# A change to a kernel

A Trainium2 kernel in Tile. Each change is traced through the code before it is run; then its result is given, and at the end why.

## The reference

~~~python
import numpy as np
import jax
import jax.numpy as jnp
def _softmax(x, axis=-1):
    return jax.nn.softmax(x, axis=axis)
def _gelu(x):
    return jax.nn.gelu(x, approximate=True)
def _silu(x):
    return jax.nn.silu(x)
def _sigmoid(x):
    return jax.nn.sigmoid(x)
def _layernorm(x, axis=-1, eps=1e-05):
    m = jnp.mean(x, axis=axis, keepdims=True)
    v = jnp.var(x, axis=axis, keepdims=True)
    return (x - m) / jnp.sqrt(v + eps)
def _scatter_add(tgt, idx, src, axis=0):
    return tgt.at[idx].add(src)
def _segment_sum(src, seg, n):
    return jax.ops.segment_sum(src, seg, n)
kernel_name = 'mk_adaln_d1_jaxref_r4_f38356'
def setup_inputs(seed: int=0):
    np.random.seed(seed)
    _w = jnp.asarray
    def _L0_attn_setup():
        import jax, jax.numpy as jnp
        import numpy as np
        HEADS = 16
        DIM_HEAD = 64
        SCALE = DIM_HEAD ** (-0.5)
        key = jax.random.key(seed)
        k1, k2, k3 = jax.random.split(key, 3)
        B, N, D = (4, 1024, 256)
        inner = HEADS * DIM_HEAD
        x = jax.random.normal(k1, (B, N, D), dtype=jnp.float32)
        w_qkv = jax.random.normal(k2, (D, 3 * inner), dtype=jnp.float32) * D ** (-0.5)
        w_out = jax.random.normal(k3, (inner, D), dtype=jnp.float32) * inner ** (-0.5)
        b_out = jnp.zeros((D,), dtype=jnp.float32)
        return {'x': x, 'w_qkv': w_qkv, 'w_out': w_out, 'b_out': b_out}
    _L0_attn_in = _L0_attn_setup()
    def _L0_ffn_setup():
        import jax, jax.numpy as jnp
        import numpy as np
        B, S, F, E, K = (4, 256, 256, 8, 2)
        H = 4 * F
        key = jax.random.key(seed)
        ks = jax.random.split(key, 7)
        def xavier(k, shape):
            fan_in, fan_out = (shape[-2], shape[-1])
            scale = jnp.sqrt(6.0 / (fan_in + fan_out))
            return jax.random.uniform(k, shape, jnp.float32, -scale, scale)
        return {'x': jax.random.normal(ks[0], (B, S, F), jnp.float32), 'Wg': xavier(ks[1], (F, E)), 'bg': jnp.zeros((E,), jnp.float32), 'W1': xavier(ks[2], (E, F, H)), 'b1': jnp.zeros((E, H), jnp.float32), 'W2': xavier(ks[3], (E, H, F)), 'b2': jnp.zeros((E, F), jnp.float32)}
    _L0_ffn_in = _L0_ffn_setup()
    _L0_c = _w((lambda *s: np.random.randn(*s).astype(np.float32) * 0.05)(1, 256))
    _L0_wmod = _w((lambda *s: np.random.randn(*s).astype(np.float32) * 0.05)(256, 6 * 256) * 256 ** (-0.5))
    _d = {'L0_attn_x': _L0_attn_in['x'], 'L0_attn_w_qkv': _L0_attn_in['w_qkv'], 'L0_attn_w_out': _L0_attn_in['w_out'], 'L0_attn_b_out': _L0_attn_in['b_out'], 'L0_ffn_Wg': _L0_ffn_in['Wg'], 'L0_ffn_bg': _L0_ffn_in['bg'], 'L0_ffn_W1': _L0_ffn_in['W1'], 'L0_ffn_b1': _L0_ffn_in['b1'], 'L0_ffn_W2': _L0_ffn_in['W2'], 'L0_ffn_b2': _L0_ffn_in['b2'], 'L0_c': _L0_c, 'L0_wmod': _L0_wmod}
    _x0 = _d['L0_attn_x']
    _d['L0_attn_x'] = jax.random.normal(jax.random.fold_in(jax.random.key(seed), 1), (1, 4096, 256), dtype=_x0.dtype)
    del _x0
    return _d
def reference(L0_attn_x, L0_attn_w_qkv, L0_attn_w_out, L0_attn_b_out, L0_ffn_Wg, L0_ffn_bg, L0_ffn_W1, L0_ffn_b1, L0_ffn_W2, L0_ffn_b2, L0_c, L0_wmod):
    def _L0_attn_ref(x, w_qkv, w_out, b_out):
        import jax, jax.numpy as jnp
        import numpy as np
        HEADS = 16
        DIM_HEAD = 64
        SCALE = DIM_HEAD ** (-0.5)
        B, N, D = x.shape
        inner = HEADS * DIM_HEAD
        qkv = x @ w_qkv
        q, k, v = jnp.split(qkv, 3, axis=-1)
        def to_heads(t):
            return t.reshape(B, N, HEADS, DIM_HEAD).transpose(0, 2, 1, 3)
        q, k, v = (to_heads(q), to_heads(k), to_heads(v))
        q = jax.nn.softmax(q * SCALE, axis=-1)
        k = jax.nn.softmax(k, axis=-2)
        context = jnp.einsum('bhnd,bhne->bhde', q, k)
        out = jnp.einsum('bhde,bhnd->bhne', context, v)
        out = out.transpose(0, 2, 1, 3).reshape(B, N, inner)
        return out @ w_out + b_out
    def _L0_ffn_ref(x, Wg, bg, W1, b1, W2, b2):
        import jax, jax.numpy as jnp
        import numpy as np
        B, S, F, E, K = (4, 256, 256, 8, 2)
        H = 4 * F
        gate_probs = jax.nn.softmax(x @ Wg + bg, axis=-1)
        k = K
        _, top_idx = jax.lax.top_k(gate_probs, k)
        expert_mask = jax.nn.one_hot(top_idx, gate_probs.shape[-1], dtype=gate_probs.dtype).sum(-2)
        selected = gate_probs * expert_mask
        selected = selected / (selected.sum(-1, keepdims=True) + 1e-08)
        h = jax.nn.gelu(jnp.einsum('bsf,efh->bseh', x, W1) + b1)
        expert_out = jnp.einsum('bseh,ehf->bsef', h, W2) + b2[None, None]
        return jnp.einsum('bsef,bse->bsf', expert_out, selected)
    x = L0_attn_x
    mod = (_silu(L0_c) @ L0_wmod).reshape(L0_c.shape[0], 6, 1, -1)
    sa, ca, ga, sb, cb, gb = (mod[:, 0], mod[:, 1], mod[:, 2], mod[:, 3], mod[:, 4], mod[:, 5])
    ga = (2 * (ga >= 0) - 1) * jnp.maximum(jnp.abs(ga), 0.25)
    gb = (2 * (gb >= 0) - 1) * jnp.maximum(jnp.abs(gb), 0.25)
    h = _layernorm(x, axis=-1) * (1 + ca) + sa
    x = x + ga * _L0_attn_ref(h, L0_attn_w_qkv, L0_attn_w_out, L0_attn_b_out)
    h = _layernorm(x, axis=-1) * (1 + cb) + sb
    x = x + gb * _L0_ffn_ref(h, L0_ffn_Wg, L0_ffn_bg, L0_ffn_W1, L0_ffn_b1, L0_ffn_W2, L0_ffn_b2)
    return x
_drawn_inputs = setup_inputs
def setup_inputs(seed=0):
    import zlib
    import numpy as np
    out = dict(_drawn_inputs(seed))
    spreads = {'L0_attn_b_out': (0.0, 0.32),
     'L0_ffn_bg': (0.0, 0.504),
     'L0_ffn_b1': (0.0, 0.512),
     'L0_ffn_b2': (0.0, 0.417)}
    factors = {}
    for name, (base, spread) in spreads.items():
        noise = np.random.default_rng([zlib.crc32(name.encode()), seed]).standard_normal(out[name].shape)
        drawn = base * np.exp(spread * noise) if base else spread * noise
        out[name] = jnp.asarray(drawn.astype(out[name].dtype))
    for name, factor in factors.items():
        out[name] = (out[name] * factor).astype(out[name].dtype)
    return out
~~~

## The kernel

This version passes the check below. Parts that the changes do not touch are left out, as marked.

~~~python
from contextlib import ExitStack
from types import SimpleNamespace
import concourse.bass as bass
import concourse.tile as tile
from concourse import mybir
from concourse.masks import make_identity
from concourse._compat import with_exitstack
from concourse.ap import dram_disjoint_views
from concourse.bass import IndirectOffsetOnAxis, ds
FP = mybir.dt.float32
I32 = mybir.dt.int32
ENG = mybir.EngineType
AF = mybir.ActivationFunctionType
ALU = mybir.AluOpType
AX = mybir.AxisListType
P = 128
EPS = 1e-5
HEADS = 16
DH = 64
TPC = 4
BLK = 256
BT = BLK // P
class InOrder:
    def __init__(self, tc, engine):
        self.tc, self.engine, self.last = tc, engine, None
    def __getattr__(self, name):
        def call(*args, **kwargs):
            ins = getattr(self.engine, name)(*args, **kwargs)
            if self.last is not None:
# ... lines 30 to 32 left out
                self.tc.add_manual_dep(ins.ins, self.last.ins.name, order, reason="issue order")
# ... lines 34 to 53 left out
):
    nc = tc.nc
    dve, act, pool = (InOrder(tc, eng) for eng in (nc.vector, nc.scalar, nc.gpsimd))
    on = SimpleNamespace(pe=nc.tensor, dve=dve, act=nc.scalar, pool=nc.gpsimd, sp=nc.sync)
    _, N, D = x.shape
    INNER = HEADS * DH
    E, _, H = w1.shape
    KB = D // P
    HB = H // P
    PAIRS = HEADS // 2
    CH = TPC * P
    NCH = N // CH
    NT = N // P
    PPB = 4
# ... lines 68 to 80 stand in the diff
    ov = out[0].rearrange("(c p t) d -> c p t d", p=P, t=TPC)
    const = ctx.enter_context(tc.tile_pool(name="const", bufs=1))
    small = ctx.enter_context(tc.tile_pool(name="small", bufs=4))
    ident = const.tile([P, P], FP, tag="ident", name="ident")
# ... lines 85 to 90 left out
    xs = [const.tile([P, TPC, D], FP, tag=f"x{i}", name=f"x{i}") for i in range(NCH)]
    hT = [const.tile([P, KB, CH], FP, tag=f"hT{i}", name=f"hT{i}") for i in range(NCH)]
    mv = const.tile([P, NT, 2], FP, tag="mv", name="mv")
    rstd = const.tile([P, NT], FP, tag="rstd", name="rstd")
# ... lines 95 to 97 left out
    weff = const.tile([P, KB, D + E], FP, tag="weff", name="weff")
    gate_w = const.tile([P, KB, 32], FP, tag="gate_w", name="gate_w")
    gate_c = const.tile([P, 2, 1, E], FP, tag="gate_c", name="gate_c")
    raw = const.tile([P, NT, E], FP, tag="raw", name="raw")
# ... lines 102 to 108 stand in the diff
    nc.gpsimd.memset(before, 1.0)
    nc.gpsimd.affine_select(
        before, before, pattern=[[1, P]], compare_op=ALU.is_gt, fill=0.0, base=0, channel_multiplier=-1
# ... lines 112 to 114 left out
    PADS = 1
    pad = const.tile([P, 1, PADS, ROW], FP, tag="pad", name="pad")
# ... lines 117 to 119 left out
    for lo, hi, base, step in (
        (0, EARLY, 0, 1),
        (EARLY, EARLY + PAIRED, 0, BT),
        (EARLY + PAIRED, NB, BT * PAIRED, 1),
        (NB, NB + E, 0, 1),
    ):
# ... lines 126 to 128 left out
    unit_no, exp_no = nums[:, :NB], nums[:, NB:]
# ... lines 130 to 136 left out
    region = const.tile([P, 1, E], FP, tag="region", name="region")
    nc.vector.tensor_scalar(region[:, 0, :], exp_no, float(N), None, ALU.mult)
    def transpose_chunk(pool, tag: str, src, i: int, col_scale: int, col_shift: int, plain):
        for kb in range(KB):
# ... lines 141 to 157 left out
    with tc.tile_pool(name="attn", bufs=1) as attn, tc.tile_pool(
        name="ps_w", bufs=2, space=bass.MemoryType.PSUM
    ) as ps_w:
        KA = NT - NCH
# ... lines 162 to 188 left out
        spare = qs_t[2].rearrange("p q w -> p (q w)")
# ... lines 190 to 197 left out
        wv = ka[0:KB]
        wvT = [ka[2 + z].rearrange("p (q f) -> p q f", f=D) for z in range(2)]
# ... lines 200 to 206 left out
        for half in range(2):
# ... lines 208 to 222 left out
        pads_v = routed.rearrange("(z g p r) w -> z p g (r w)", p=P, r=PADS, g=8)
        for z in range(E * N // (8 * P * PADS)):
# ... lines 225 to 231 stand in the diff
                nc.tensor.matmul(
                    pw[:, half * 512 : (half + 1) * 512],
                    hT[i][:, kb, t * P : (t + 1) * P],
                    w[:, kb, half * 512 : (half + 1) * 512],
# ... lines 236 to 238 left out
        with tc.tile_pool(name="ps_t", bufs=4, space=bass.MemoryType.PSUM) as ps_t:
# ... lines 240 to 411 left out
        with tc.tile_pool(name="ps_c", bufs=1, space=bass.MemoryType.PSUM) as ps_c:
            groups = [list(range(q, min(q + PPB, PAIRS))) for q in range(0, PAIRS, PPB)]
            pctx = [
                ps_c.tile([P, PPB, HW], FP, tag=f"c{g}", name=f"pctx{g}")
# ... lines 416 to 421 left out
            for acc in pctx:
                nc.tensor.matmul(
                    acc, zeros[:, 0, :], zeros[:, :, :HW].to_broadcast([1, PPB, HW]),
                    start=True, stop=False,
# ... lines 426 to 431 stand in the diff
            def exponents(s: int):
                n = order[s]
                ek = k_tile(n)
                qs, qv = split(s)
# ... lines 436 to 446 left out
                act.activation(ek, ek, AF.Exp)
            def softmax(s: int):
                _, qv = split(s)
# ... lines 450 to 456 stand in the diff
                    for j, q in enumerate(pairs):
                        for h in range(2):
                            nc.tensor.matmul(
                                pctx[g][h * DH : (h + 1) * DH, j, :],
# ... lines 461 to 475 left out
            for s in range(NT + LAG):
                if s < NT:
# ... lines 478 to 504 stand in the diff
                nc.vector.reciprocal(zr[:, q0 : q0 + nq, :], pctx[g][:, :nq, DH:HW])
                for hh in range(2):
                    r = slice(hh * DH, (hh + 1) * DH)
# ... lines 508 to 524 left out
            for kb in range(KB):
                pw = ps_w.tile([P, D], FP, tag="w", name="pw")
                for q in range(PAIRS):
                    nc.tensor.matmul(
                        pw,
                        wvT[q // 4][:, q % 4, kb * P : (kb + 1) * P],
                        m_sb[q // 4][:, q % 4, :],
                        start=(q == 0),
                        stop=(q == PAIRS - 1),
# ... lines 534 to 546 stand in the diff
                ins.ins, other.ins, reason="the early blocks hold rows of the first chunks only"
            )
        mine.append(ins)
    residual_psum = ExitStack()
    ps_r = residual_psum.enter_context(
        tc.tile_pool(name="ps_r", bufs=3, space=bass.MemoryType.PSUM)
    )
    ps_s = residual_psum.enter_context(
# ... lines 555 to 574 stand in the diff
            for kb in range(KB):
                on.pe.transpose(
                    turned[:, fb, kb * P : (kb + 1) * P], weff[:, kb, fb * P : (fb + 1) * P], ident
# ... lines 578 to 580 left out
        def rest():
            pw = ps_s.tile([P, KB, E], FP, tag="s", name="pwg")
            for kb in range(KB):
                for fb in range(KB):
                    on.pe.matmul(
                        pw[:, kb, :], weff_t[:, fb, kb * P : (kb + 1) * P], gate_w[:, fb, :E],
                        start=(fb == 0), stop=(fb == KB - 1),
                    )
# ... lines 589 to 619 stand in the diff
        def variance(self):
            t = self.tiles
            on.dve.tensor_scalar(rstd[:, t], mv[:, t, 1], EPS, None, ALU.add)
# ... lines 623 to 642 stand in the diff
            self.n0, self.nt = chunks[0] * TPC, len(chunks) * TPC
            self.full = [P, self.nt, E]
        def per_token(self, name):
            return gate.tile([P, GT, 1], FP, tag=name, name=name)[:, : self.nt, :]
        def per_expert(self, name):
            return gate.tile([P, GT, E], FP, tag=name, name=name)[:, : self.nt, :]
        def first_greatest(self, hot, src, name):
            best = self.per_token(f"{name}_best")
            on.dve.tensor_reduce(best, src, AX.X, ALU.max)
            on.dve.tensor_tensor(hot, src, best.to_broadcast(self.full), ALU.is_equal)
# ... lines 653 to 672 stand in the diff
            self.prob = prob = self.per_expert("prob")
            on.dve.tensor_tensor(
                prob, raw[:, tiles, :], later[:, tiles, :] if added is None else added, ALU.add
            )
            on.dve.tensor_tensor(
                prob, prob, rstd[:, tiles].unsqueeze(2).to_broadcast(full), ALU.mult
            )
            on.dve.tensor_tensor(prob, prob, gate_c[:, 0].to_broadcast(full), ALU.add)
            top = self.per_token("top")
            on.dve.tensor_reduce(top, prob, AX.X, ALU.max)
            on.dve.tensor_tensor(prob, prob, top.to_broadcast(full), ALU.subtract)
        def power(self):
            on.act.activation(self.prob, self.prob, AF.Exp)
        def choose(self):
            full, prob = self.full, self.prob
            tot = self.per_token("tot")
# ... lines 689 to 699 stand in the diff
            self.first_greatest(self.hots[:, 1], rest, "hot2")
            self.both = self.per_expert("both")
            on.dve.tensor_tensor(self.both, self.hots[:, 0], self.hots[:, 1], ALU.add)
        def places(self):
            self.pp = psum_of("pp", GT, E)[:, : self.nt, :]
            on.pe.matmul(self.pp, before, self.both, start=True, stop=False)
            for t in range(self.nt - 1):
                on.pe.matmul(
                    self.pp[:, t + 1 :, :],
                    ones,
                    self.both[:, t : t + 1, :].to_broadcast([P, self.nt - 1 - t, E]),
                    start=False,
                    stop=False,
# ... lines 713 to 730 stand in the diff
            on.dve.tensor_tensor(seen[:, 0, :], seen[:, 0, :], self.here, ALU.add)
            of_hot = gate.tile([P, 2, GT, E], FP, tag="of_hot", name="of_hot")[:, :, :nt, :]
# ... lines 733 to 759 stand in the diff
        i = flat(f"{name}_i", dtype=I32)
        f = flat(f"{name}_f")
        on.dve.tensor_scalar(f, src, float(add), None, ALU.add)
        on.dve.tensor_copy(i, f)
        on.dve.tensor_scalar(i, i, shift, None, ALU.arith_shift_right)
        on.dve.tensor_copy(dst, i)
    def running(dst, src, name):
        wide = table.tile([P, E, E], FP, tag=f"{name}_w", name=f"{name}_w")
        on.dve.tensor_tensor(wide, src.unsqueeze(1).to_broadcast([P, E, E]), upto, ALU.mult)
        on.dve.tensor_reduce(dst, wide, AX.X, ALU.add)
    def counts(name):
        pn = psum_of(f"p{name}", 1, E)[:, 0, :]
        on.pe.matmul(pn, ones, seen[:, 0, :], start=True, stop=True)
# ... lines 773 to 779 stand in the diff
        def of(x):
            return x.unsqueeze(1).to_broadcast(wide)
        own = table.tile(wide, FP, tag=f"{name}_own", name=f"{name}_own")
        tmp = table.tile(wide, FP, tag=f"{name}_tmp", name=f"{name}_tmp")
        info = table.tile([P, 2, nb], FP, tag=f"{name}_info", name=f"{name}_info")
        on.dve.tensor_tensor(own, fb, of(lo), ALU.is_ge)
# ... lines 786 to 792 stand in the diff
        if kinds == 1:
            on.dve.tensor_copy(mine[:, b0 : b0 + nb, :], own)
        else:
            on.dve.tensor_tensor(
                mine[:, b0 : b0 + nb, :], own[:, :, :E], own[:, :, E:], ALU.add
            )
        of_expert = tmp[:, :, :E]
        on.dve.tensor_tensor(
            of_expert,
            mine[:, b0 : b0 + nb, :],
            exp_no.unsqueeze(1).to_broadcast([P, nb, E]),
            ALU.mult,
        )
        on.dve.tensor_reduce(info[:, 1, :], of_expert, AX.X, ALU.add)
        on.dve.tensor_copy(where[:, :, b0 : b0 + nb], info)
# ... lines 808 to 821 stand in the diff
        lo, hi, base = flat("lo2", 2 * E), flat("hi2", 2 * E), flat("base2", 2 * E)
        two, bottom = flat("two"), flat("bottom", 1)
        whole(units, cnt, 7, P - 1, "units")
        on.dve.tensor_tensor(units, units, taken[:, 0, :], ALU.subtract)
# ... lines 826 to 833 left out
        on.dve.tensor_tensor(lo[:, E:], hi[:, E:], single, ALU.subtract)
        on.dve.scalar_tensor_tensor(
            base[:, :E], taken[:, 0, :], float(P), region[:, 0, :], ALU.mult, ALU.add
        )
# ... lines 838 to 887 stand in the diff
            where[0:1, 0, b : b + 1], engines=[ENG.SP], min_val=0, max_val=E * N - nt * P,
            skip_runtime_bounds_check_because=IN_RANGE,
        )
        e = nc.values_load(
# ... lines 892 to 898 stand in the diff
        xg = xpool.tile([P, BT, ROW], FP, tag="xg", name="xg")
        ins = on.sp.dma_start(
            xg[:, :nt, :], routed[ds(first, nt * P), :].rearrange("(j p) w -> p j w", p=P)
# ... lines 902 to 908 stand in the diff
        return xg, w1_sb, b1_sb, w2_sb, b2_sb
    def prepare(b: int, xg):
        nt = tiles_of(b)
        xT = bpool.tile([P, KB, BLK], FP, tag="xT", name="xT")
        for kb in range(KB):
# ... lines 914 to 918 left out
            on.act.activation(
                xT[:, kb, : nt * P], pt[:, : nt * P], AF.Identity,
                bias=mod_sb[:, 2, kb : kb + 1], scale=mod_sb[:, 3, kb : kb + 1],
# ... lines 922 to 924 left out
        nt = tiles_of(b)
        who = npool.tile([P, BT], I32, tag="who", name="who")
# ... lines 927 to 936 left out
        rows = tiles_of(b) * P
# ... lines 938 to 952 left out
    def project(b: int, gl, w2_sb, b2_sb, who, gs):
        ys = []
        for j in range(tiles_of(b)):
            py = ps_b.tile([P, D], FP, tag="b", name="py")
            for hb in range(HB):
                on.pe.matmul(
                    py,
                    gl[:, hb, j * P : (j + 1) * P],
                    w2_sb[:, hb, :],
                    start=(hb == 0),
                    stop=(hb == HB - 1),
                )
# ... lines 965 to 976 stand in the diff
        done = []
        for j in range(len(ys)):
            ins = on.pool.indirect_dma_start(
                acc[:, j, :], None, out[0], IndirectOffsetOnAxis(ap=who[:, j : j + 1], axis=0),
# ... lines 981 to 986 stand in the diff
                out[0], IndirectOffsetOnAxis(ap=who[:, j : j + 1], axis=0), acc[:, j, :], None,
                bounds_check=N - 1, oob_is_err=False,
            )
            for i, other in done:
                if i != j:
                    tc.declare_no_dep(
# ... lines 993 to 998 stand in the diff
    def psum_of(name: str, *shape):
        if ps_a is None:
            return ps_s.tile([P, *shape], FP, tag="s", name=name)
        return ps_a.tile([P, *shape], FP, tag="a", name=name)
    def table_for(func):
        on.act.activation(spare, spare, func)
# ... lines 1005 to 1078 stand in the diff
    assert sorted(order_of) == list(range(NB))
    pending = None
    loads[1] = load(1)
    xT = prepare(0, loads[0][0])
    for s, b in enumerate(order_of):
        if s == EARLY:
            on.pe, on.dve, on.act, on.sp = nc.tensor, nc.vector, nc.scalar, nc.sync
        xg, w1_sb, b1_sb, w2_sb, b2_sb = loads.pop(b)
        if s + 2 < NB:
            loads[order_of[s + 2]] = load(order_of[s + 2])
        gl = hidden(b, xT, b1_sb, w1_sb)
        if s + 1 < NB:
            xT = prepare(order_of[s + 1], loads[order_of[s + 1]][0])
# ... lines 1092 to 1109 stand in the diff
]
_OUTS = [((1, 4096, 256), "float32")]
def kernel(**inputs):
# ... lines 1113 to 1119 left out
    for name in _INS:
        a = _np.ascontiguousarray(inputs[name])
        arrays[f"in_{name}_dram"] = a
        args.append(nc.dram_tensor(f"in_{name}_dram", a.shape, _mybir.dt.from_np(a.dtype), kind="ExternalInput").ap())
    for i, (shape, dtype) in enumerate(_OUTS):
        dt = _mybir.dt.from_np(_np.dtype(dtype))
        args.append(nc.dram_tensor(f"out_{i}_dram", shape, dt, kind="ExternalOutput").ap())
# ... lines 1127 to 1131 left out
~~~

## The check

Each version is built for the chip and then run in the instruction-level simulator with its race detector on. The run must end, and the outputs must be finite and agree with the reference within bounds. A version can fail by a data race, a semaphore race, a deadlock, NaN or inf, wrong values, a read of memory that it has not written, or a refusal by the build. The simulator fills memory that was never written with NaN and refuses most reads of bytes that still belong to an earlier tile. Tile gives a tile its slot at its first write; tiles of one tag take their slots in the order in which the code first writes them, while other ready work may be reordered; a deadlock over slots is found when the kernel is built.

## Change 1, to the kernel above

~~~diff
--- before.py
+++ after.py
@@ -68,13 +68,13 @@
     HW = DH + 1
     CW = 2 * HW
     SCALE = DH ** (-0.5)
-    FIRST = 2
-    EARLY = 9
+    FIRST = 3
+    EARLY = 5
     PAIRED = 27
     NB = EARLY + PAIRED + E
-    assert 2 * FIRST * CH - E * (P - 1) > (EARLY - 1) * P
-    assert 2 * N // P + E - 1 <= EARLY + 2 * PAIRED + E
-    GT = 2 * TPC
+    assert 2 * FIRST * CH - E * (BLK - 1) > (EARLY - 1) * BLK
+    assert 2 * N // P + E - 1 <= BT * (EARLY + PAIRED) + E
+    GT = 3 * TPC
     ROW = D + E + 8
     NOWHERE = 1 << 20
     xv = x[0].rearrange("(c p t) d -> c p t d", p=P, t=TPC)
@@ -102,7 +102,6 @@
     gab_bc = const.tile([P, D], FP, tag="gab_bc", name="gab_bc")
     bg_bc = const.tile([P, 1, E], FP, tag="bg_bc", name="bg_bc")
     routed = tc.dram_tile([E * N, ROW], FP, name="routed")
-    early_y = tc.dram_tile([(EARLY + 1) * P, D], FP, name="early_y")
     b1_d = tc.dram_tile([E, P, HB], FP, name="b1_d")
     b2_d = tc.dram_tile([E, D], FP, name="b2_d")
     before = const.tile([P, P], FP, tag="before", name="before")
@@ -225,7 +224,6 @@
             nc.sync.dma_start(
                 pads_v[z], pad.rearrange("p o r w -> p o (r w)").to_broadcast([P, 8, PADS * ROW])
             )
-        nc.sync.dma_start(early_y[EARLY * P :, :], pad[:, 0, 0, :D])
         def project_half(pw, n: int, half: int, w):
             i, t = divmod(n, TPC)
             for kb in range(KB):
@@ -426,6 +424,16 @@
                 )
             order = list(range(KA, NT)) + list(range(KA))
             LAG = 3
+            def turn_wv(q: int):
+                pv = ps_c.tile([P, 2, D], FP, tag="b", name="pv")
+                for j in range(2):
+                    for kb in range(KB):
+                        nc.tensor.transpose(
+                            pv[:, j, kb * P : (kb + 1) * P],
+                            wv[kb][:, (q + j) * P : (q + j + 1) * P],
+                            ident,
+                        )
+                nc.scalar.activation(wvT[q // 4][:, q % 4 : q % 4 + 2, :], pv, AF.Identity)
             def split(s: int):
                 qs = qs_t[s % NQ]
                 return qs, qs.rearrange("p q (h w) -> p q h w", w=HW)[:, :, :, :DH]
@@ -450,7 +458,7 @@
                 qsum = small.tile([P, PAIRS, 2, 1], FP, tag="qsum", name="qsum")
                 dve.tensor_reduce(qsum, qv, AX.X, ALU.add)
                 dve.reciprocal(qsum, qsum)
-                pool.tensor_tensor(qv, qv, qsum.to_broadcast([P, PAIRS, 2, DH]), ALU.mult)
+                (pool if s < NT - 2 else dve).tensor_tensor(qv, qv, qsum.to_broadcast([P, PAIRS, 2, DH]), ALU.mult)
             def add_context(s: int):
                 ek, qs = k_tile(order[s]), qs_t[s % NQ]
                 for g, pairs in enumerate(groups):
@@ -478,27 +486,16 @@
                     exponents(s)
                 if 1 <= s <= NT:
                     softmax(s - 1)
+                if s in (NT - 2, NT - 1, NT + 1, NT + 2):
+                    turn_wv({NT - 2: 0, NT - 1: 2, NT + 1: 4, NT + 2: 6}[s])
                 if s >= LAG:
                     add_context(s - LAG)
                     after_context(s - LAG)
-                    n = order[s - LAG]
-                    if n < KA and s % 2:
-                        i = n // 2
-                        if i < NCH:
-                            pool.tensor_tensor(
-                                xs[i], xs[i], gab_bc.unsqueeze(1).to_broadcast([P, TPC, D]), ALU.add
-                            )
-                    if n in (8, 10, 12, 14):
-                        q = n - 8
-                        pv = ps_c.tile([P, 2, D], FP, tag="b", name="pv")
-                        for j in range(2):
-                            for kb in range(KB):
-                                nc.tensor.transpose(
-                                    pv[:, j, kb * P : (kb + 1) * P],
-                                    wv[kb][:, (q + j) * P : (q + j + 1) * P],
-                                    ident,
-                                )
-                        nc.scalar.activation(wvT[q // 4][:, q % 4 : q % 4 + 2, :], pv, AF.Identity)
+                    i, rest = divmod(order[s - LAG], 3)
+                    if i < NCH and rest == 0:
+                        pool.tensor_tensor(
+                            xs[i], xs[i], gab_bc.unsqueeze(1).to_broadcast([P, TPC, D]), ALU.add
+                        )
             zr = small.tile([P, PAIRS, 1], FP, tag="zr", name="zr")
             for g, pairs in enumerate(groups):
                 nq, q0 = len(pairs), pairs[0]
@@ -534,13 +531,16 @@
                     )
                 nc.vector.tensor_tensor(weff[:, kb, :D], pw, ga_bc, ALU.mult)
     gate = ctx.enter_context(tc.tile_pool(name="gate", bufs=2))
+    rowpool = ctx.enter_context(tc.tile_pool(name="row", bufs=4))
     table = ctx.enter_context(tc.tile_pool(name="table", bufs=1))
-    wpool = ctx.enter_context(tc.tile_pool(name="experts", bufs=3))
+    w1_pool = ctx.enter_context(tc.tile_pool(name="w1", bufs=3))
+    w2_pool = ctx.enter_context(tc.tile_pool(name="w2", bufs=4))
     xpool = ctx.enter_context(tc.tile_pool(name="inputs", bufs=4))
     npool = ctx.enter_context(tc.tile_pool(name="numbers", bufs=10))
     bpool = ctx.enter_context(tc.tile_pool(name="block", bufs=2))
     lists = dram_disjoint_views(routed, 2 * NT)
     early_loads, later_sends = [], []
+    early_adds, later_stores = [], []
     def apart(ins, mine, others):
         for other in others:
             tc.declare_no_dep(
@@ -555,20 +555,19 @@
         tc.tile_pool(name="ps_s", bufs=2, space=bass.MemoryType.PSUM)
     )
     later = table.tile([P, NT, E], FP, tag="later", name="later")
-    def residual(i: int, cols: int):
-        pair = []
-        for t in range(TPC):
-            if t % 2 == 0:
-                pair.append(ps_r.tile([P, 2, 512], FP, tag="r", name="po"))
+    def residual(i: int, half: int, cols: int):
+        po = ps_r.tile([P, 2, 512], FP, tag="r", name="po")
+        for z in range(2):
+            t = 2 * half + z
             for kb in range(KB):
                 on.pe.matmul(
-                    pair[-1][:, t % 2, :cols],
+                    po[:, z, :cols],
                     hT[i][:, kb, t * P : (t + 1) * P],
                     weff[:, kb, :cols],
                     start=(kb == 0),
                     stop=(kb == KB - 1),
                 )
-        return pair
+        return po
     def attention_logits():
         turned = ps_s.tile([P, KB, D], FP, tag="s", name="turned")
         for fb in range(KB):
@@ -589,31 +588,35 @@
             on.dve.tensor_copy(weff[:, :, D:], pw)
         return rest
     def first_logits():
-        pl = ps_s.tile([P, FIRST * TPC, E], FP, tag="s", name="pl")
-        for n in range(FIRST * TPC):
-            i, t = divmod(n, TPC)
+        pl = ps_s.tile([P, TPC, E], FP, tag="s", name="pl")
+        for t in range(TPC):
             for kb in range(KB):
                 on.pe.matmul(
-                    pl[:, n, :], hT[i][:, kb, t * P : (t + 1) * P], weff[:, kb, D:],
+                    pl[:, t, :], hT[0][:, kb, t * P : (t + 1) * P], weff[:, kb, D:],
                     start=(kb == 0), stop=(kb == KB - 1),
                 )
         return pl
     def parked(i: int):
         return hT[i].rearrange("p kb (z d) -> p (kb z) d", d=D)
+    def keep_logits(i: int, half: int, po):
+        n = i * TPC + 2 * half
+        on.act.activation(later[:, n : n + 2, :], po[:, :, D : D + E], AF.Identity)
     def park(i: int):
-        for h, po in enumerate(residual(i, D + E)):
-            n = i * TPC + 2 * h
-            on.act.activation(parked(i)[:, 2 * h : 2 * h + 2, :], po[:, :, :D], AF.Identity)
-            on.act.activation(later[:, n : n + 2, :], po[:, :, D : D + E], AF.Identity)
-    def add(i: int, pair=None):
-        if pair is None:
-            on.dve.tensor_tensor(xs[i], xs[i], parked(i), ALU.add)
-        else:
-            for h, po in enumerate(pair):
-                two = xs[i][:, 2 * h : 2 * h + 2, :]
-                on.dve.tensor_tensor(two, two, po[:, :, :D], ALU.add)
+        for half in range(2):
+            po = residual(i, half, D + E)
+            on.act.activation(
+                parked(i)[:, 2 * half : 2 * half + 2, :], po[:, :, :D], AF.Identity
+            )
+            keep_logits(i, half, po)
+    def add_half(i: int, half: int, po):
+        two = xs[i][:, 2 * half : 2 * half + 2, :]
+        on.dve.tensor_tensor(two, two, po[:, :, :D], ALU.add)
+    def chunk_stats(i: int):
         for t in range(TPC):
             stats(i, t)
+    def add(i: int):
+        on.dve.tensor_tensor(xs[i], xs[i], parked(i), ALU.add)
+        chunk_stats(i)
     class Norm:
         def __init__(self, *chunks):
             self.tiles = slice(chunks[0] * TPC, (chunks[-1] + 1) * TPC)
@@ -623,20 +626,39 @@
         def root(self):
             t = self.tiles
             on.act.activation(rstd[:, t], rstd[:, t], AF.Sqrt)
+        def iterate(self):
+            v, y = mv[:, self.tiles, 1], rstd[:, self.tiles]
+            bits = [
+                table.tile([P, NT], I32, tag=f"bits{z}", name=f"bits{z}")[:, self.tiles]
+                for z in range(2)
+            ]
+            var, z = (x.bitcast(FP) for x in bits)
+            on.dve.tensor_scalar(var, v, EPS, None, ALU.add)
+            on.dve.tensor_scalar(bits[1], bits[0], 1, None, ALU.arith_shift_right)
+            on.dve.tensor_scalar(
+                y.bitcast(I32), bits[1], -1.0, float(0x5F3759DF), ALU.mult, ALU.add
+            )
+            for _ in range(4):
+                on.dve.tensor_tensor(z, y, y, ALU.mult)
+                on.dve.scalar_tensor_tensor(z, z, -0.5, var, ALU.mult, ALU.mult)
+                on.dve.scalar_tensor_tensor(y, z, 1.5, y, ALU.add, ALU.mult)
+            self.shifts()
         def finish(self):
             t = self.tiles
             on.dve.reciprocal(rstd[:, t], rstd[:, t])
+            self.shifts()
+        def shifts(self):
+            t = self.tiles
             on.dve.scalar_tensor_tensor(
                 shift[:, t], mv[:, t, 0], -1.0, rstd[:, t], ALU.mult, ALU.mult
             )
     shift = table.tile([P, NT], FP, tag="shift", name="shift")
     def store(i: int):
-        on.sp.dma_start(ov[i], xs[i])
+        ins = on.sp.dma_start(ov[i], xs[i])
+        if i >= FIRST:
+            apart(ins, later_stores, early_adds)
     seen = table.tile([P, 1, E], FP, tag="seen", name="seen")
     nc.vector.memset(seen, 0.0)
-    NF = FIRST * TPC
-    early_hots = table.tile([P, 2, NF, E], FP, tag="early_hots", name="early_hots")
-    early_dest = table.tile([P, 2, NF, 1], FP, tag="early_dest", name="early_dest")
     class Route:
         def __init__(self, *chunks):
             self.chunks = chunks
@@ -653,20 +675,22 @@
             on.dve.tensor_tensor(hot, hot, rank.to_broadcast(self.full), ALU.mult)
             on.dve.tensor_reduce(best, hot, AX.X, ALU.max)
             on.dve.tensor_tensor(hot, hot, best.to_broadcast(self.full), ALU.is_equal)
-        def rows(self):
-            self.row = gate.tile([P, GT, ROW], FP, tag="row", name="row")[:, : self.nt, :]
-            for c, i in enumerate(self.chunks):
-                rows = self.row[:, c * TPC : (c + 1) * TPC, :]
+        def begin_rows(self):
+            self.row = []
+            for i in self.chunks:
+                row = rowpool.tile([P, TPC, ROW], FP, tag="row", name="row")
                 on.pool.tensor_copy(
-                    rows[:, :, D + E :].bitcast(I32),
+                    row[:, :, D + E :].bitcast(I32),
                     token[:, i, :].unsqueeze(2).to_broadcast([P, TPC, ROW - D - E]),
                 )
-                for t in range(TPC):
-                    n = i * TPC + t
-                    on.act.activation(
-                        rows[:, t, :D], xs[i][:, t, :], AF.Identity,
-                        bias=shift[:, n : n + 1], scale=rstd[:, n : n + 1],
-                    )
+                self.row.append(row)
+        def rows(self, c: int = 0):
+            for t in range(TPC):
+                n = self.n0 + c * TPC + t
+                on.act.activation(
+                    self.row[c][:, t, :D], xs[self.chunks[c]][:, t, :], AF.Identity,
+                    bias=shift[:, n : n + 1], scale=rstd[:, n : n + 1],
+                )
         def distances(self, added=None):
             full = self.full
             tiles = slice(self.n0, self.n0 + self.nt)
@@ -689,11 +713,7 @@
             on.dve.tensor_reduce(tot, prob, AX.X, ALU.add)
             on.dve.reciprocal(tot, tot)
             on.dve.tensor_tensor(prob, prob, tot.to_broadcast(full), ALU.mult)
-            if self.n0 < FIRST * TPC:
-                self.hots = early_hots[:, :, self.n0 : self.n0 + self.nt, :]
-            else:
-                self.hots = gate.tile([P, 2, GT, E], FP, tag="hots", name="hots")
-                self.hots = self.hots[:, :, : self.nt, :]
+            self.hots = gate.tile([P, 2, GT, E], FP, tag="hots", name="hots")[:, :, : self.nt, :]
             self.first_greatest(self.hots[:, 0], prob, "hot1")
             rest = self.per_expert("rest")
             on.dve.scalar_tensor_tensor(rest, self.hots[:, 0], -4.0, prob, ALU.mult, ALU.add)
@@ -713,18 +733,23 @@
                 )
             on.pe.matmul(self.pp, ones, seen.to_broadcast(self.full), start=False, stop=True)
         def weigh(self):
-            sel = self.row[:, :, D : D + E]
+            sel = self.prob
             tot = self.per_token("tot2")
             on.dve.tensor_tensor(sel, self.prob, self.both, ALU.mult)
             on.dve.tensor_reduce(tot, sel, AX.X, ALU.add)
             on.dve.tensor_scalar(tot, tot, 1e-8, None, ALU.add)
             on.dve.reciprocal(tot, tot)
-            on.dve.tensor_tensor(sel, sel, tot.to_broadcast(self.full), ALU.mult)
+            for c, row in enumerate(self.row):
+                tiles = slice(c * TPC, (c + 1) * TPC)
+                on.dve.tensor_tensor(
+                    row[:, :, D : D + E], sel[:, tiles, :],
+                    tot[:, tiles, :].to_broadcast([P, TPC, E]), ALU.mult,
+                )
             self.here = gate.tile([P, E], FP, tag="here", name="here")
             on.dve.tensor_reduce(
                 self.here, self.both.rearrange("p t e -> p e t"), AX.X, ALU.add
             )
-        def send(self):
+        def aim(self):
             nt = self.nt
             place = self.per_expert("place")
             on.dve.tensor_tensor(place, self.pp, region.to_broadcast(self.full), ALU.add)
@@ -733,27 +758,29 @@
             on.dve.tensor_tensor(
                 of_hot, self.hots, place.unsqueeze(1).to_broadcast([P, 2, nt, E]), ALU.mult
             )
-            if self.n0 < FIRST * TPC:
-                dest = early_dest[:, :, self.n0 : self.n0 + nt, :]
-            else:
-                dest = gate.tile([P, 2, GT, 1], FP, tag="dest", name="dest")[:, :, :nt, :]
+            dest = gate.tile([P, 2, GT, 1], FP, tag="dest", name="dest")[:, :, :nt, :]
             on.dve.tensor_reduce(dest, of_hot, AX.X, ALU.add)
-            dest_i = gate.tile([P, 2, GT], I32, tag="dest_i", name="dest_i")[:, :, :nt]
-            on.dve.tensor_copy(dest_i, dest[:, :, :, 0])
-            for t in range(nt):
+            self.dest = gate.tile([P, 2, GT], I32, tag="dest_i", name="dest_i")[:, :, :nt]
+            on.dve.tensor_copy(self.dest, dest[:, :, :, 0])
+        def send(self):
+            for t in range(self.nt):
                 for k in range(2):
                     ins = on.pool.indirect_dma_start(
                         lists[(self.n0 + t) * 2 + k],
-                        IndirectOffsetOnAxis(ap=dest_i[:, k, t : t + 1], axis=0),
-                        self.row[:, t, :],
+                        IndirectOffsetOnAxis(ap=self.dest[:, k, t : t + 1], axis=0),
+                        self.row[t // TPC][:, t % TPC, :],
                         None,
                     )
                     if self.chunks[0] >= FIRST:
                         apart(ins, later_sends, early_loads)
+        def rest(self):
+            self.places()
+            self.weigh()
+            self.aim()
+            self.send()
     mine = table.tile([P, NB, E], FP, tag="mine", name="mine")
     where = table.tile([P, 2, NB], I32, tag="where", name="where")
     taken = table.tile([P, 1, E], FP, tag="taken", name="taken")
-    early_lo = table.tile([P, 1, E], FP, tag="early_lo", name="early_lo")
     def flat(name, n=E, dtype=FP):
         return table.tile([P, n], dtype, tag=name, name=name)
     def whole(dst, src, shift: int, add: int, name):
@@ -773,7 +800,7 @@
         cnt = flat(name)
         on.dve.tensor_copy(cnt, pn)
         return cnt
-    def lookup(b0: int, nb: int, first, lo, hi, base, kinds: int, name):
+    def lookup(b0: int, nb: int, first, lo, hi, base, rows: int, kinds: int, name):
         K = kinds * E
         wide = [P, nb, K]
         fb = first.unsqueeze(2).to_broadcast(wide)
@@ -786,7 +813,7 @@
         on.dve.tensor_tensor(tmp, fb, of(hi), ALU.is_lt)
         on.dve.tensor_tensor(own, own, tmp, ALU.mult)
         on.dve.tensor_tensor(tmp, fb, of(lo), ALU.subtract)
-        on.dve.tensor_scalar(tmp, tmp, float(P), None, ALU.mult)
+        on.dve.tensor_scalar(tmp, tmp, float(rows), None, ALU.mult)
         on.dve.tensor_tensor(tmp, tmp, of(base), ALU.add)
         on.dve.tensor_tensor(tmp, tmp, own, ALU.mult)
         on.dve.tensor_reduce(info[:, 0, :], tmp, AX.X, ALU.add)
@@ -808,14 +835,14 @@
     def early_table():
         cnt = counts("cnt1")
         nfull, lo, hi = flat("nfull"), flat("lo1"), flat("hi1")
-        whole(nfull, cnt, 7, 0, "nfull")
+        whole(nfull, cnt, 8, 0, "nfull")
         running(hi, nfull, "hi1")
         on.dve.tensor_tensor(lo, hi, nfull, ALU.subtract)
         on.dve.tensor_scalar(lo, lo, float(EARLY), None, ALU.min)
         on.dve.tensor_scalar(hi, hi, float(EARLY), None, ALU.min)
         on.dve.tensor_tensor(taken[:, 0, :], hi, lo, ALU.subtract)
-        on.dve.tensor_copy(early_lo[:, 0, :], lo)
-        lookup(0, EARLY, unit_no[:, :EARLY], lo, hi, region[:, 0, :], 1, "t1")
+        on.dve.tensor_scalar(taken[:, 0, :], taken[:, 0, :], float(BT), None, ALU.mult)
+        lookup(0, EARLY, unit_no[:, :EARLY], lo, hi, region[:, 0, :], BLK, 1, "t1")
     def late_table():
         cnt = counts("cnt2")
         units, pairs, single = flat("units"), flat("pairs"), flat("single")
@@ -838,50 +865,13 @@
         on.dve.scalar_tensor_tensor(
             base[:, E:], two, float(P), base[:, :E], ALU.mult, ALU.add
         )
-        lookup(EARLY, NB - EARLY, unit_no[:, EARLY:NB], lo, hi, base, 2, "t2")
-    early_i = table.tile([P, 2, NF], I32, tag="early_i", name="early_i")
-    def early_places():
-        full = [P, 2, NF, E]
-        wide = gate.tile(full, FP, tag="of_hot", name="early_w")
-        end, shift = (
-            table.tile([P, 2, NF, 1], FP, tag=f"early_{x}", name=f"early_{x}") for x in "es"
-        )
-        limit = table.tile([P, 1, E], FP, tag="limit", name="limit")
-        start = table.tile([P, 1, E], FP, tag="start", name="start")
-        on.dve.scalar_tensor_tensor(limit, taken, float(P), region, ALU.mult, ALU.add)
-        on.dve.scalar_tensor_tensor(start, early_lo, float(-P), region, ALU.mult, ALU.add)
-        for x, of in ((end, limit), (shift, start)):
-            on.dve.tensor_tensor(
-                wide, early_hots, of.unsqueeze(1).to_broadcast(full), ALU.mult
-            )
-            on.dve.tensor_reduce(x, wide, AX.X, ALU.add)
-        on.dve.tensor_tensor(end, early_dest, end, ALU.is_lt)
-        on.dve.tensor_tensor(shift, early_dest, shift, ALU.subtract)
-        on.dve.scalar_tensor_tensor(shift, shift, float(-EARLY * P), end, ALU.add, ALU.mult)
-        on.dve.tensor_scalar(shift, shift, float(EARLY * P), None, ALU.add)
-        on.dve.tensor_copy(early_i, shift[:, :, :, 0])
-    def early_got(c: int, k: int):
-        return parked(FIRST + 2 * c + k)
-    def early_gather(c: int, k: int):
-        for t in range(TPC):
-            on.pool.indirect_dma_start(
-                early_got(c, k)[:, t, :], None, early_y,
-                IndirectOffsetOnAxis(ap=early_i[:, k, c * TPC + t : c * TPC + t + 1], axis=0),
-            )
-    def early_sum(c: int):
-        on.pool.tensor_tensor(early_got(c, 0), early_got(c, 0), early_got(c, 1), ALU.add)
-    def early_add(c: int):
-        on.pool.dma_start(xs[c], ov[c])
-        on.pool.tensor_tensor(xs[c], xs[c], early_got(c, 0), ALU.add)
-        on.pool.dma_start(ov[c], xs[c])
+        lookup(EARLY, NB - EARLY, unit_no[:, EARLY:NB], lo, hi, base, P, 2, "t2")
     w1_v = w1.rearrange("e (kb p) h -> e p kb h", p=P)
     w2_v = w2.rearrange("e (hb p) f -> e p hb f", p=P)
     IN_RANGE = "the table holds rows and experts that exist"
-    accs = [table.tile([P, BT, D], FP, tag=f"acc{z}", name=f"acc{z}") for z in range(2)]
-    for acc in accs:
-        nc.gpsimd.memset(acc, 0.0)
+    accs = [parked(0)[:, BT * z : BT * (z + 1), :] for z in range(2)]
     def tiles_of(b: int):
-        return BT if EARLY <= b < EARLY + PAIRED else 1
+        return BT if b < EARLY + PAIRED else 1
     def load(b: int):
         nt = tiles_of(b)
         first = nc.values_load(
@@ -892,7 +882,7 @@
             where[0:1, 1, b : b + 1], engines=[ENG.SP], min_val=0, max_val=E - 1,
             skip_runtime_bounds_check_because=IN_RANGE,
         )
-        w1_sb = wpool.tile([P, KB, H], FP, tag="w1", name="w1_sb")
+        w1_sb = w1_pool.tile([P, KB, H], FP, tag="w1", name="w1_sb")
         on.sp.dma_start(w1_sb, w1_v[ds(e, 1)].squeeze(0))
         b1_sb = xpool.tile([P, HB], FP, tag="b1", name="b1_sb")
         on.sp.dma_start(b1_sb, b1_d[ds(e, 1)].squeeze(0))
@@ -902,7 +892,7 @@
         )
         if b < EARLY:
             apart(ins, early_loads, later_sends)
-        w2_sb = wpool.tile([P, HB, D], FP, tag="w2", name="w2_sb")
+        w2_sb = w2_pool.tile([P, HB, D], FP, tag="w2", name="w2_sb")
         on.sp.dma_start(w2_sb, w2_v[ds(e, 1)].squeeze(0))
         b2_sb = xpool.tile([P, D], FP, tag="b2", name="b2_sb")
         on.sp.dma_start(b2_sb, b2_d[ds(e, 1)].squeeze(0).partition_broadcast(P))
@@ -965,12 +955,10 @@
             y = xpool.tile([P, D], FP, tag=f"y{j}", name="y")
             on.dve.scalar_tensor_tensor(y, py, gs[:, j : j + 1], gb_bc, ALU.mult, ALU.mult)
             on.dve.scalar_tensor_tensor(y, b2_sb, gs[:, j : j + 1], y, ALU.mult, ALU.add)
-            if b < EARLY:
-                on.sp.dma_start(early_y[b * P : (b + 1) * P, :], y)
             ys.append(y)
         return ys
     n_added = 0
-    def add_to_out(ys, who):
+    def add_to_out(b: int, ys, who):
         nonlocal n_added
         acc = accs[n_added % len(accs)]
         n_added += 1
@@ -981,6 +969,8 @@
                 bounds_check=N - 1, oob_is_err=False,
             )
             done.append((j, ins))
+            if b < EARLY:
+                apart(ins, early_adds, later_stores)
         for j, y in enumerate(ys):
             on.pool.tensor_tensor(acc[:, j, :], acc[:, j, :], y, ALU.add)
             ins = on.pool.indirect_dma_start(
@@ -993,6 +983,8 @@
                         ins.ins, other.ins, reason="a token is at most once among an expert's rows"
                     )
             done.append((j, ins))
+            if b < EARLY:
+                apart(ins, early_adds, later_stores)
     on.pe, on.dve, on.act, on.pool, on.sp = (
         InOrder(tc, e) for e in (nc.tensor, nc.vector, nc.scalar, nc.gpsimd, nc.sync)
     )
@@ -1005,74 +997,69 @@
     spare = table.tile([P, 1], FP, tag="spare", name="spare")
     nc.vector.memset(spare, 1.0)
     ps_a = None
-    first, second = Route(0), Route(1)
-    n0, n1, n23, n47 = Norm(0), Norm(1), Norm(2, 3), Norm(4, 5, 6, 7)
+    routes = [Route(0), Route(1), Route(2), Route(3, 4), Route(5, 6, 7)]
+    norms = [Norm(*r.chunks) for r in routes]
     table_for(AF.Sqrt)
     more_columns = attention_logits()
-    po0 = residual(0, D)
-    more_columns()
-    po1 = residual(1, D)
-    add(0, po0)
-    n0.variance()
-    n0.root()
+    for half in range(2):
+        po = residual(0, half, D)
+        if half == 0:
+            more_columns()
+        add_half(0, half, po)
+    second = [residual(1, half, D + E) for half in range(2)]
     pl = first_logits()
-    add(1, po1)
-    n1.variance()
-    n1.root()
-    table_for(AF.Exp)
-    n0.finish()
-    n1.finish()
-    first.distances(pl[:, :TPC, :])
-    first.power()
-    first.rows()
-    second.distances(pl[:, TPC:, :])
-    second.power()
-    park(2)
-    second.rows()
-    first.choose()
-    first.places()
-    first.weigh()
-    first.send()
-    park(3)
-    second.choose()
-    second.places()
-    second.weigh()
-    second.send()
+    chunk_stats(0)
+    for i, (r, norm) in enumerate(zip(routes[:FIRST], norms)):
+        norm.variance()
+        norm.root()
+        table_for(AF.Exp)
+        norm.finish()
+        r.distances(pl if i == 0 else None)
+        r.begin_rows()
+        r.power()
+        r.rows()
+        if i == 0:
+            for half in range(2):
+                add_half(1, half, second[half])
+                keep_logits(1, half, second[half])
+        park(i + 2)
+        r.choose()
+        r.rest()
+        store(i)
+        if i == 0:
+            chunk_stats(1)
+        elif i == 1:
+            add(2)
     early_table()
-    for i in range(4, NCH):
+    for i in range(FIRST + 2, NCH):
         park(i)
     loads = {0: load(0)}
-    r23, r45, r67 = Route(2, 3), Route(4, 5), Route(6, 7)
-    add(2)
+    r34, norm = routes[3], norms[3]
     add(3)
-    n23.variance()
-    n23.root()
-    n23.finish()
+    add(4)
+    norm.variance()
+    norm.root()
     table_for(AF.Exp)
-    r23.distances()
-    r23.power()
-    r23.rows()
+    norm.finish()
+    r34.distances()
+    r34.begin_rows()
+    r34.power()
+    r34.rows(0)
+    r34.rows(1)
+    r34.choose()
+    r34.rest()
     residual_psum.close()
     ps_a = ctx.enter_context(tc.tile_pool(name="ps_a", bufs=5, space=bass.MemoryType.PSUM))
     ps_b = ctx.enter_context(tc.tile_pool(name="ps_b", bufs=3, space=bass.MemoryType.PSUM))
+    last = routes[4]
     steps = {
-        (0, 1): [r23.choose, r23.places, r23.weigh, r23.send],
-        (0, 2): [lambda: add(4), lambda: add(5)],
-        (1, 2): [lambda: add(6), lambda: add(7), n47.variance],
-        (2, 1): [n47.root, n47.finish],
-        (2, 2): [r45.distances, r67.distances, r45.rows],
-        (3, 1): [r45.power, r67.power, r45.choose, r45.places, r45.weigh, r45.send],
-        (3, 2): [r67.rows],
-        (4, 1): [r67.choose, r67.places, r67.weigh, r67.send],
-        (5, 1): [late_table],
-        (6, 2): [early_places] + [lambda i=i: store(i) for i in range(0, 4)],
-        (7, 2): [lambda i=i: store(i) for i in range(4, NCH)],
+        (0, 1): [lambda i=i: add(i) for i in last.chunks] + [norms[4].iterate, last.distances],
+        (1, 1): [last.power, last.begin_rows, lambda: last.rows(0), lambda: last.rows(1), last.choose],
+        (1, 2): [last.rest],
+        (2, 1): [lambda: last.rows(2), late_table],
+        (2, 2): [lambda: store(3), lambda: store(4)],
+        (3, 2): [lambda: store(5), lambda: store(6), lambda: store(7)],
     }
-    for z in range(4):
-        steps[EARLY + 2 + z, 3] = [lambda z=z: early_gather(*divmod(z, 2))]
-    for c in range(FIRST):
-        steps[EARLY + 6 + c, 3] = [lambda c=c: early_sum(c)]
-        steps[EARLY + 8 + 4 * c, 3] = [lambda c=c: early_add(c)]
     order_of = list(range(EARLY)) + list(range(EARLY, EARLY + 3))
     for j in range(E):
         order_of += [EARLY + 3 + 3 * j + z for z in range(3)] + [EARLY + PAIRED + j]
@@ -1092,18 +1079,13 @@
         for step in steps.get((s, 1), []):
             step()
         who, gs = weights_of(b, xg)
-        if pending is not None:
-            ys = project(*pending)
-            for step in steps.get((s, 2), []):
-                step()
-            if pending[0] >= EARLY:
-                add_to_out(ys, pending[-2])
-        for step in steps.get((s, 2), []) if pending is None else []:
+        ys = project(*pending) if pending is not None else None
+        for step in steps.get((s, 2), []):
             step()
-        for step in steps.get((s, 3), []):
-            step()
+        if ys is not None:
+            add_to_out(pending[0], ys, pending[-2])
         pending = (b, gl, w2_sb, b2_sb, who, gs)
-    add_to_out(project(*pending), pending[-2])
+    add_to_out(pending[0], project(*pending), pending[-2])
 _INS = [
     "L0_attn_x", "L0_attn_w_qkv", "L0_attn_w_out", "L0_attn_b_out", "L0_ffn_Wg", "L0_ffn_bg",
     "L0_ffn_W1", "L0_ffn_b1", "L0_ffn_W2", "L0_ffn_b2", "L0_c", "L0_wmod",
~~~

### Trace

1. The hunks, in order.
- Constants: FIRST 2→3, EARLY 9→5, NB 44→40, GT 8→12, with both asserts restated.
- `early_y` and its pad write go.
- `turn_wv` moves the `pv` transposes (PSUM tag "b") to s = 30, 31, 33, 34. The last two softmax multiplies go to DVE. The `gab_bc` adds go to every third n.
- Pools: `rowpool` with 4 slots, w1 with 3, w2 with 4.
- `residual` works by half. `first_logits` covers chunk 0. New: `keep_logits`, `add_half`, `chunk_stats`, `Norm.iterate`.
- `store` and the early adds are declared apart.
- `Route`: `row` becomes a list of tiles, `rows(c)` is called per chunk, `send` is split into `aim` and `send`, and `rest` is added.
- The tables use 256-row early blocks, `accs` alias `hT[0]`, and blocks below 32 have two tiles.
- The schedule has five routes and a new `steps`, and `add_to_out` runs for every block.

2. Constants. 2·3·512 − 8·255 = 1032 > 4·256 = 1024, so at least 5 full blocks exist. 8192/128 + 7 = 71 <= 2·32 + 8 = 72. `order_of` holds 5 + 3 + 8·4 = 40 entries: paired blocks end at 5+3+21+2 = 31 and singles are 32 to 39. These close.

3. Does `turn_wv` overwrite a live k tile? `wvT` lies in ka[2] and ka[3], whose contexts are taken at s = 3+8+2 = 13 and 14, and the first turn is at s = 30. The last, 34, is below NT+LAG = 35. The `wv` load is among omitted lines, but the turns only move later than before (old n = 8 was s = 19). The softmax multiply on DVE has SBUF operands only. The `gab_bc` adds hit n = 0, 3, ..., 21, giving i = 0..7 once each, while n = 24, 27, 30 give i = 8, 9, 10 and are rejected.

4. PSUM in the prologue. `ps_r` has 3 slots of 4 KiB, 6 banks; `ps_s` has 2 banks; 8 in all. The r tiles are: residual(0,0) slot 0, (0,1) slot 1, (1,0) slot 2, (1,1) slot 0 after `add_half(0, 0)`. In park(2), the halves need slot 1, read by `add_half(0, 1)`, and slot 2, read by `add_half(1, 0)` and `keep_logits`. Those readers are written before park(2), so no cycle appears. Each matmul is 256 or 264 columns inside one 512-column bank. `pl` is tag "s" allocation 3 and waits for `turned`, already consumed.

5. Who writes `later` for chunk 1? `keep_logits(1, ...)` in trip i = 0, before `routes[1].distances(None)` in trip 1. Its source columns D:D+E need `weff[:, :, D:]`, written by `more_columns()` before `second`. Statistics of chunk 1 come at the end of trip 0, and `add(2)` at the end of trip 1 reads parked(2) from trip 0. All are in time.

6. `accs` are `parked(0)` slices [P, 2, 256] of `hT[0]`. Chunk 0 is not parked, and `first_logits` is the last reader. The bytes were written as hT data, so a skipped out-of-bounds row leaves finite values, which the dropped scatter discards. The removed memset therefore leaves no unwritten bytes.

7. Early tables. `whole(nfull, cnt, 8, 0, ...)` takes floor(cnt/256), the lookup multiplies by BLK = 256, and `taken` is scaled by BT = 2 into 128-row units, matching `units - taken` and `taken * P`. Late needs at most 71 − 10 = 61 units against 62. The split between pairs and singles is partly omitted.

8. Is dropping the order of early adds and later stores safe? Early blocks are full blocks of rows from chunks 0..2, tokens below 1536, while the exempt stores cover chunks 3..7. The bytes are disjoint. Whether a late gather keeps its own wait on store(3..7), once an early scatter into `out[0]` stands between them in the history, depends on bookkeeping the lines do not show. This stays an open possibility.

9. Row slots. First writes run: routes 0, 1, 2 → slots 0, 1, 2; route (3,4) → slots 3, 0; route (5,6,7) → slots 1, 2, 3. The eighth tile takes slot 3 after the sends of chunk 3, which precede it on the Pool queue. No deadlock.

10. Who fills each row tile before it is sent? `begin_rows` writes only `row[:, :, D + E :]`, 8 columns from 264. `weigh` writes `row[:, :, D : D + E]`, columns 256..263. Columns 0..255 come only from `rows(c)`. Routes 0..2 call `r.rows()` with c = 0 before `r.rest()`, and `r34` calls `rows(0)` and `rows(1)` before `r34.rest()`. Both are complete.

11. The last route has three chunks. At (1, 1): `last.begin_rows`, `rows(0)`, `rows(1)`, `last.choose`. At (1, 2): `last.rest`. At (2, 1): `lambda: last.rows(2), late_table`. Does `rest` send chunk 7? `rest` calls `self.send()`, which runs `for t in range(self.nt)` with nt = 12 and reads `self.row[t // TPC][:, t % TPC, :]`. Trip t = 0 reads row[0], filled. Trip t = 7 reads row[1][:, 3], filled. Trip t = 8 reads row[2][:, 0, :], all 272 columns, and t = 11 reads row[2][:, 3, :]. At that point row[2] has columns 256..271 only.

12. Can the order be rescued by the scheduler? The loop runs (1, 2) in trip s = 1 and (2, 1) in trip s = 2. Traced dependencies follow program order, so `rows(2)` is a later write against an earlier read, and it must wait for the sends. Nothing makes the sends wait for it. By step 9, row[2] sits in slot 3, last holding the chunk 3 row tile, so columns 0..255 still carry that tile's bytes. The read is certain on every schedule.

13. Remaining places. `iterate` writes `bits[0]` through `var` before the shift reads it, and seeds y before the loop. `late_table` at (2, 1) follows the last `seen` update in `aim` and precedes load(5), made at s = 3. w2 gains one 8 KiB slot and w1 none; a full space total cannot be formed.

14. Ranking: the possible weakness of step 8 would show after block 5. Step 11 is met in trip s = 1, independent of timing: the indirect sends of chunk 7 read 256 columns per partition that their tile has not written. The forecast is a refused read of another tile's bytes.

Verdict before the run: it reads memory that it has not written, or goes out of bounds (chance of passing: 3 in 100).

### Result

The version produced NaN or inf.

~~~text
NonfiniteError: dt.float32@spare_2049_set:[[1, 128], [1, 1]]_acted has 128 nonfinite elements, 100%
~~~

## Trying a fix

The message names the activation that writes `spare` and finds all 128 of its one-column elements nonfinite. `table_for` runs `on.act.activation(spare, spare, func)` in place on a tile set once to 1.0, so its calls compound. Sqrt leaves 1. The new prologue loop calls `table_for(AF.Exp)` once per trip, giving 2.718, 15.15 and about 3.8e6; the call before `norm.finish()` of chunks 3 and 4 is the fourth and overflows fp32 to inf. The old schedule made only two Exp calls. A repair can keep the input constant at every call; a separate output column does that for any count. Step 11 of the trace found a second fault, not reached yet: `last.rest` sends `row[2]` before `last.rows(2)` fills it, so that call moves ahead of the sends.

~~~diff
--- before.py
+++ after.py
@@ -994,6 +994,6 @@
         return ps_a.tile([P, *shape], FP, tag="a", name=name)
     def table_for(func):
-        on.act.activation(spare, spare, func)
-    spare = table.tile([P, 1], FP, tag="spare", name="spare")
+        on.act.activation(spare[:, 1:2], spare[:, 0:1], func)
+    spare = table.tile([P, 2], FP, tag="spare", name="spare")
     nc.vector.memset(spare, 1.0)
     ps_a = None
@@ -1056,6 +1056,6 @@
         (0, 1): [lambda i=i: add(i) for i in last.chunks] + [norms[4].iterate, last.distances],
         (1, 1): [last.power, last.begin_rows, lambda: last.rows(0), lambda: last.rows(1), last.choose],
-        (1, 2): [last.rest],
-        (2, 1): [lambda: last.rows(2), late_table],
+        (1, 2): [lambda: last.rows(2), last.rest],
+        (2, 1): [late_table],
         (2, 2): [lambda: store(3), lambda: store(4)],
         (3, 2): [lambda: store(5), lambda: store(6), lambda: store(7)],
~~~

Column 0 stays 1.0, so every Sqrt or Exp call writes 1 or 2.718. The third row tile of the last route is complete before its sends, and its slot waits only for chunk 3's earlier sends, so no cycle is added. `spare` grows by 4 bytes per partition, perhaps within padding. The failing version already built, which speaks for space and slots. The main remaining risk is the declared independence of early adds and later stores, from step 8. A pass is more likely than not. Chance of passing: 76 in 100.

The patched version passed the check.

The run confirms that constant input in column 0 cures the `spare` overflow; the patched version was not run on a chip. It also passed with `last.rows(2)` ahead of `last.rest`, but no run tested that move alone. The change's placement of those four activations behind the sends is given up. The end of the (1, 1) list, beside the other `rows` calls, would serve as well. No other part of the change is undone.

## Why change 1 failed

The deciding rule is arithmetic from the code: repeated Exp from 1.0 stays in fp32 for three calls, and the fourth exceeds the limit, since exp overflows above about 88.7. The passing kernel had the same in-place line, but its two Exp calls ended at 15.2.

For the second fault, the rule is program order: a write placed after a read waits for that read and cannot supply it.

On a chip the inf would stay in `spare`, which no printed line outside `table_for` reads. That failure alone is therefore likely harmless there (not run); the checker objects.

The trace in hindsight. The forecast was wrong: it named a refused read, while the run met an inf in `spare`, which no step traced.

Step 14 errs in "The forecast is a refused read of another tile's bytes". The fourth Exp stands in the prologue, before `last.begin_rows` and before the Exp in `last.power` on the same ordered ScalarE issue, so the inf comes first.

Steps 10 to 12 hold: chunk 7 was sent before `rows(2)`. This is sound from the code, but the failing run stopped before it, and the patched version mends it together with the first fault. It could send wrong rows on a chip (not run).

Step 8's doubt rests on unprinted bookkeeping. The patched version passed with the race detector on and with the early adds and later stores still declared apart, so no race showed there. Step 7 left a split on omitted lines, and the check of the patched version found no wrong values.

To carry over. When a change adds calls to a helper that applies a function in place to a persistent dummy tile, iterate its value across all calls: the third Exp from 1.0 is finite in fp32, the fourth is not.
